# A change to a kernel

A Trainium2 kernel in Tile for eight cores. Each change is traced through the code before it is run; then its result is given, and at the end why.

## The reference

~~~python
import numpy as np
import jax
import jax.numpy as jnp
def _softmax(x, axis=-1):
    return jax.nn.softmax(x, axis=axis)
def _gelu(x):
    return jax.nn.gelu(x, approximate=True)
def _silu(x):
    return jax.nn.silu(x)
def _sigmoid(x):
    return jax.nn.sigmoid(x)
def _layernorm(x, axis=-1, eps=1e-05):
    m = jnp.mean(x, axis=axis, keepdims=True)
    v = jnp.var(x, axis=axis, keepdims=True)
    return (x - m) / jnp.sqrt(v + eps)
def _scatter_add(tgt, idx, src, axis=0):
    return tgt.at[idx].add(src)
def _segment_sum(src, seg, n):
    return jax.ops.segment_sum(src, seg, n)
kernel_name = 'mk_adj_resnorm_d2_adj_r2_a782b7'
def setup_float32(seed: int=0):
    np.random.seed(seed)
    _w = jnp.asarray
    def _rec_inputs():
        import jax
        import jax.numpy as jnp
        _gk = jax.random.key(0)
        x = -0.0002928 + 1 * jax.random.normal(jax.random.fold_in(_gk, 1), (2048, 512), jnp.float32)
        _a = jax.random.bernoulli(jax.random.fold_in(_gk, 2), 0.00390625, (2048, 2048))
        _af = _a.astype(jnp.float32)
        adj = _af
        return (x, adj)
    x, adj = _rec_inputs()
    def _L0_gnn_setup():
        import jax, jax.numpy as jnp
        import numpy as np
        N = 2048
        D_IN = 512
        H = 16
        DH = D_IN // H
        ALPHA = 0.2
        MASK_VAL = -65500.0
        key = jax.random.key(0)
        ks = jax.random.split(key, 7)
        x = jax.random.normal(ks[0], (N, D_IN), dtype=jnp.float32)
        adj = jax.random.randint(ks[1], (N, N), 0, 2).astype(jnp.float32)
        s = 1.0 / np.sqrt(D_IN)
        W_seq = jax.random.normal(ks[2], (D_IN, D_IN), dtype=jnp.float32) * s
        a1 = jax.random.normal(ks[3], (DH,), dtype=jnp.float32) / np.sqrt(DH)
        a2 = jax.random.normal(ks[4], (DH,), dtype=jnp.float32) / np.sqrt(DH)
        W_out = jax.random.normal(ks[5], (D_IN, D_IN), dtype=jnp.float32) * s
        b_out = jax.random.normal(ks[6], (D_IN,), dtype=jnp.float32) * 0.01
        return {'x': x, 'adj': adj, 'W_seq': W_seq, 'a1': a1, 'a2': a2, 'W_out': W_out, 'b_out': b_out}
    _L0_gnn_all = _L0_gnn_setup()
    _L0_gnn_in = {k: v for k, v in _L0_gnn_all.items() if k in ('W_seq', 'a1', 'a2', 'W_out', 'b_out')}
    del _L0_gnn_all
    def _L1_gnn_setup():
        import jax, jax.numpy as jnp
        import numpy as np
        N = 4096
        D = 512
        def adjacent_mat(adj):
            adj = adj + jnp.eye(adj.shape[0], dtype=adj.dtype)
            deg = jnp.sum(adj, axis=1)
            dinv = jnp.where(deg > 0, deg ** (-0.5), 0.0).astype(adj.dtype)
            return dinv[:, None] * adj * dinv[None, :]
        key = jax.random.key(0)
        k1, k2 = jax.random.split(key)
        x = jax.random.normal(k1, (N, D), dtype=jnp.float32)
        Coefficient2 = 1e-08 * jnp.ones((N, N), dtype=jnp.float32)
        A = jax.random.uniform(k2, (N, N), dtype=jnp.float32)
        return {'x': x, 'Coefficient2': Coefficient2, 'A': A}
    _L1_gnn_all = _L1_gnn_setup()
    _L1_gnn_in = {k: v for k, v in _L1_gnn_all.items() if k in ()}
    del _L1_gnn_all
    return {'x': x, 'adj': adj, 'L0_gnn_W_seq': _L0_gnn_in['W_seq'], 'L0_gnn_a1': _L0_gnn_in['a1'], 'L0_gnn_a2': _L0_gnn_in['a2'], 'L0_gnn_W_out': _L0_gnn_in['W_out'], 'L0_gnn_b_out': _L0_gnn_in['b_out']}
def reference_float32(x, adj, L0_gnn_W_seq, L0_gnn_a1, L0_gnn_a2, L0_gnn_W_out, L0_gnn_b_out):
    import jax
    import jax.numpy as jnp
    def _L0_gnn_ref(x, adj, W_seq, a1, a2, W_out, b_out):
        import jax, jax.numpy as jnp
        import numpy as np
        N = 2048
        D_IN = 512
        H = 16
        DH = D_IN // H
        ALPHA = 0.2
        MASK_VAL = -65500.0
        seq = (x @ W_seq).reshape(N, H, DH)
        score1 = jnp.einsum('nhd,d->hn', seq, a1)
        score2 = jnp.einsum('nhd,d->hn', seq, a2)
        scores = score1[:, :, None] + score2[:, None, :]
        scores = jax.nn.leaky_relu(scores, negative_slope=ALPHA)
        scores = scores + (1.0 - adj)[None, :, :] * MASK_VAL
        attn = jax.nn.softmax(scores, axis=-1)
        hidden = jnp.einsum('hij,jhd->ihd', attn, seq).reshape(N, D_IN)
        hidden = hidden @ W_out + b_out
        return jax.nn.elu(hidden)
    def _L1_gnn_ref(x, Coefficient2, A):
        import jax, jax.numpy as jnp
        import numpy as np
        N = 4096
        D = 512
        def adjacent_mat(adj):
            adj = adj + jnp.eye(adj.shape[0], dtype=adj.dtype)
            deg = jnp.sum(adj, axis=1)
            dinv = jnp.where(deg > 0, deg ** (-0.5), 0.0).astype(adj.dtype)
            return dinv[:, None] * adj * dinv[None, :]
        A_c = jax.lax.stop_gradient(A)
        adj = adjacent_mat((A_c + A_c.T) * 0.5)
        y = Coefficient2 @ adj
        y = y @ x
        return y
    x = _layernorm(x + _L0_gnn_ref(x, adj, L0_gnn_W_seq, L0_gnn_a1, L0_gnn_a2, L0_gnn_W_out, L0_gnn_b_out), axis=-1)
    x = _layernorm(x + _L1_gnn_ref(x, adj, adj), axis=-1)
    return x
_drawn_inputs = setup_float32
def setup_float32(seed=0):
    import zlib
    import numpy as np
    out = dict(_drawn_inputs(seed))
    spreads = {}
    factors = {}
    for name, (base, spread) in spreads.items():
        noise = np.random.default_rng([zlib.crc32(name.encode()), seed]).standard_normal(out[name].shape)
        drawn = base * np.exp(spread * noise) if base else spread * noise
        out[name] = jnp.asarray(drawn.astype(out[name].dtype))
    for name, factor in factors.items():
        out[name] = (out[name] * factor).astype(out[name].dtype)
    return out
def setup_inputs():
    return {k: jnp.asarray(v).astype(jnp.bfloat16) for k, v in setup_float32(0).items()}
def reference(**inputs):
    out = reference_float32(**{k: v.astype(jnp.float32) for k, v in inputs.items()})
    return jax.tree.map(lambda v: v.astype(jnp.bfloat16), out)
~~~

## The kernel

This version passes the check below.

~~~python
import math
from contextlib import ExitStack
from concourse import mybir
import concourse.bass as bass
from concourse.masks import make_identity
from concourse.replica_groups import get_cc_xor_peer_info
BF = mybir.dt.bfloat16
F32 = mybir.dt.float32
ALU = mybir.AluOpType
ACTF = mybir.ActivationFunctionType
AX = mybir.AxisListType
N, D, H, DH = 2048, 512, 16, 32
R = 256
JT = 16
HE = 9
HA = H - HE
NP = 4
HV = DH + 1
VW = H * HV
HW = HE * HV + 1
GROUPS = [list(range(8))]
LN_EPS = 1e-5
CLAMP = 24.5
S2MAX = 30.0
FAR = 1048576.0
ITILES = ((0, 96), (96, 96), (192, 64))
NC = 4
CW = D // NC
def input_shard_spec():
    return {}
def kernel(tc, ins, outs):
    nc = tc.nc
    x_in, adj = ins["x"], ins["adj"]
    w_in, a1_in, a2_in = ins["L0_gnn_W_seq"], ins["L0_gnn_a1"], ins["L0_gnn_a2"]
    wo_in, b_in = ins["L0_gnn_W_out"], ins["L0_gnn_b_out"]
    out = outs[0]
    with ExitStack() as ctx:
        cst = ctx.enter_context(tc.tile_pool(name="cst", bufs=1))
        wk = ctx.enter_context(tc.tile_pool(name="wk", bufs=2))
        ps = ctx.enter_context(tc.tile_pool(name="ps", bufs=5, space=bass.MemoryType.PSUM))
        ap_ = ctx.enter_context(tc.tile_pool(name="ap_", bufs=1, space=bass.MemoryType.PSUM))
        sh = ctx.enter_context(tc.tile_pool(name="sh", bufs=1))
        big = ctx.enter_context(tc.tile_pool(name="big", bufs=2))
        ctx.enter_context(tc.manual_schedule())
        V, A, G, P = nc.vector, nc.scalar, nc.gpsimd, nc.tensor
        def bank(shape, dt, name):
            return ps.tile(shape, dt, name=name, tag="bank")
        def held(i, shape, dt, name):
            return ap_.tile(shape, dt, name=name, tag=f"att{i}")
        x_sb = cst.tile([128, 2, D], BF, name="x_sb")
        w_sb = cst.tile([128, 4, D], BF, name="w_sb")
        wo_sb = cst.tile([128, 4, D], BF, name="wo_sb")
        ar = cst.tile([128, 3, N], BF, name="ar")
        ac = cst.tile([128, JT, R], BF, name="ac")
        a12 = cst.tile([128, 2, DH], BF, name="a12")
        b_bc = cst.tile([128, D], BF, name="b_bc")
        nc.sync.dma_start(a12[:, 0, :], a1_in[:].partition_broadcast(128))
        nc.sync.dma_start(a12[:, 1, :], a2_in[:].partition_broadcast(128))
        for i in range(2):
            A.dma_start(w_sb[:, 2 * i:2 * i + 2], w_in.rearrange("(k p) f -> p k f", p=128)[:, 2 * i:2 * i + 2])
        pid = nc.sync.partition_id()
        nc.sync.dma_start(x_sb[:], x_in[bass.ds(pid * R, R), :].rearrange("(t p) f -> p t f", p=128))
        for q, (lo, n) in enumerate(ITILES):
            nc.sync.dma_start(ar[0:n, q, :], adj[bass.ds(pid * R + lo, n), :])
        zero = cst.tile([128, 512], BF, name="zero")
        V.memset(zero[:], 0.0)
        warm = bank([128, 512], F32, "warm")
        def keep_warm(n, w=512):
            for _ in range(n):
                P.matmul(warm[:, 0:w], zero[:, 0:128], zero[:, 0:w], start=True, stop=True)
        keep_warm(6)
        tiny = cst.tile([128, 1], F32, name="tiny")
        A.activation(tiny[:], zero[:, 0:1], ACTF.Exp)
        ident = cst.tile([128, 128], BF, name="ident")
        make_identity(nc, ident[:])
        ident2 = cst.tile([128, 128], BF, name="ident2")
        ones = cst.tile([128, 128], BF, name="ones")
        V.memset(ones[:], 1.0)
        eps = cst.tile([128, 1], F32, name="eps")
        V.memset(eps[:], LN_EPS)
        mhalf = cst.tile([128, 2], F32, name="mhalf")
        V.memset(mhalf[:], -0.5)
        wa = cst.tile([128, 4, 112], BF, name="wa")
        V.memset(wa[:], 0.0)
        mr = sh.tile([128, 3, N], BF, name="mr", tag="b")
        V.memset(mr[64:96, 2, :], 0.0)
        V.tensor_scalar(out=ident2[:], in0=ident[:], scalar1=2.0, scalar2=None, op0=ALU.mult)
        dg = cst.tile([128, 3, HE, 96], BF, name="dg")
        G.memset(dg[64:96, 2], 0.0)
        G.memset(dg[96:112], -1.0)
        G.affine_select(out=dg[96:112].rearrange("p q h i -> p q h i"), in_=dg[96:112], compare_op=ALU.is_equal, fill=0.0, base=0,
                        pattern=[[0, 3], [-1, HE], [0, 96]], channel_multiplier=1)
        dm = cst.tile([128, DH], BF, name="dm")
        bm = cst.tile([128, 4], BF, name="bm")
        with nc.allow_low_precision("sums of an identity"):
            V.tensor_reduce(out=dm[:], in_=ident[:].rearrange("p (g d) -> p d g", d=DH), axis=AX.X, op=ALU.add)
            V.tensor_reduce(out=bm[:], in_=ident[:].rearrange("p (g d) -> p g d", d=DH), axis=AX.X, op=ALU.add)
        ad = cst.tile([128, 2, DH], BF, name="ad")
        V.tensor_tensor(out=ad[:], in0=a12[:], in1=dm[:].unsqueeze(1).to_broadcast([128, 2, DH]), op=ALU.mult)
        acol = cst.tile([128, 2], F32, name="acol")
        V.tensor_reduce(out=acol[:], in_=ad[:], axis=AX.X, op=ALU.add)
        blk = cst.tile([128, 2, 4], BF, name="blk")
        V.tensor_tensor(out=blk[:], in0=acol[:].unsqueeze(2).to_broadcast([128, 2, 4]), in1=bm[:].unsqueeze(1).to_broadcast([128, 2, 4]), op=ALU.mult)
        wT = cst.tile([128, 4, 4, 128], BF, name="wT")
        pw = [bank([128, 2, 4, 128], BF, f"pw{i}") for i in range(2)]
        for k in range(4):
            for c in range(4):
                P.transpose(pw[k // 2][:, k % 2, c, :], w_sb[:, k, c * 128:(c + 1) * 128], ident[:])
        A.copy(wT[:, 0:2], pw[0][:])
        V.tensor_copy(wT[:, 2:4], pw[1][:])
        xT = cst.tile([128, 4, R], BF, name="xT")
        px = [bank([128, 2, R], BF, f"px{i}") for i in range(2)]
        for k in range(4):
            for t in range(2):
                P.transpose(px[k // 2][:, k % 2, t * 128:(t + 1) * 128], x_sb[:, t, k * 128:(k + 1) * 128], ident[:])
        A.copy(xT[:, 0:2], px[0][:])
        V.tensor_copy(xT[:, 2:4], px[1][:])
        pwa = bank([128, 4, 2, H], F32, "pwa")
        for k in range(4):
            for c in range(4):
                P.matmul(pwa[:, k, :, 4 * c:4 * c + 4], wT[:, k, c, :], blk[:], start=True, stop=True, skip_group_check=True)
        V.tensor_copy(wa[:, :, 96:112], pwa[:, :, 1, :])
        V.tensor_copy(wa[:, :, HA:H], pwa[:, :, 0, 0:HE])
        V.tensor_copy(wa[:, :, 0:HA], pwa[:, :, 0, HE:H])
        s1w = cst.tile([128, 4, H], BF, name="s1w")
        A.copy(s1w[:], pwa[:, :, 0, :])
        seq = [held(0, [128, D], F32, "seq0"), None]
        sc = held(2, [128, 2, H], F32, "sc")
        def project(t, ks):
            for k in ks:
                P.matmul(seq[t][:], xT[:, k, t * 128:(t + 1) * 128], w_sb[:, k, :], start=(k == 0), stop=(k == 3))
        project(0, (0, 1))
        for t in range(2):
            for k in range(4):
                P.matmul(sc[:, t, :], xT[:, k, t * 128:(t + 1) * 128], wa[:, k, 96:112], start=(k == 0), stop=(k == 3), skip_group_check=True)
        sT_ps = bank([112, R], F32, "sT_ps")
        for k in range(4):
            P.matmul(sT_ps[:], wa[:, k, :], xT[:, k, :], start=(k == 0), stop=(k == 3))
        pc = bank([128, 3, HE], F32, "pc")
        for q, (lo, n) in enumerate(ITILES):
            for k in range(4):
                P.matmul(pc[0:n, q, :], xT[:, k, lo:lo + n], wa[:, k, HA:H], start=(k == 0), stop=(k == 3), skip_group_check=True)
        project(0, (2, 3))
        rm = cst.tile([128, 3], F32, name="rm")
        V.memset(rm[:], 1.0)
        rd_ = cst.tile([128, 3, 96], BF, name="rd_")
        eb = cst.tile([128, 3, HE], BF, name="eb")
        V.memset(eb[:], 0.0)
        def row_max(q):
            n = ITILES[q][1]
            V.tensor_scalar(out=mr[0:n, q, :], in0=ar[0:n, q, :], scalar1=-3e38, scalar2=None, op0=ALU.max, op1=ALU.max, accum_out=rm[0:n, q:q + 1])
        def row_mask(q):
            n = ITILES[q][1]
            V.tensor_scalar(out=mr[0:n, q, :], in0=ar[0:n, q, :], scalar1=rm[0:n, q:q + 1], scalar2=None, op0=ALU.is_equal)
        arT = cst.tile([128, JT, R], BF, name="arT")
        mT = cst.tile([128, JT, R], BF, name="mT")
        rmb = cst.tile([128, R], BF, name="rmb")
        ebc = cst.tile([128, HA, R], BF, name="ebc")
        def transpose_group(j4):
            pm = bank([128, 4, R], BF, "pm")
            for q, (lo, n) in enumerate(ITILES):
                for g in range(4):
                    jb = j4 * 4 + g
                    P.transpose(pm[:, g, lo:lo + n], ar[0:n, q, jb * 128:(jb + 1) * 128], ident[0:n, 0:n])
            A.copy(arT[:, j4 * 4:j4 * 4 + 4, :], pm[:])
        def mask_group(j4, odd):
            js = slice(j4 * 4 + odd, j4 * 4 + 4, 2)
            V.tensor_tensor(out=mT[:, js, :], in0=arT[:, js, :], in1=rmb[:].unsqueeze(1).to_broadcast([128, 2, R]), op=ALU.is_equal)
        row_max(0)
        row_max(1)
        rT = cst.tile([128, R], BF, name="rT")
        eT = cst.tile([HA, R], BF, name="eT")
        mine_f = cst.tile([128, 2, VW // 2], F32, name="mine_f")
        every_f = sh.tile([128, 2, 8, VW // 2], F32, name="every_f", tag="a")
        mine_r = cst.tile([128, 2, H], F32, name="mine_r")
        every_r = cst.tile([128, 8, 2, H], F32, name="every_r")
        mine = mine_f[:].bitcast(BF)
        every = every_f[:].bitcast(BF)
        mv = mine[:].rearrange("p t (h c) -> p t h c", c=HV)
        e1 = cst.tile([128, 2, H], F32, name="e1")
        rb = cst.tile([128, 2, H], BF, name="rb")
        mine2 = cst.tile([128, 2, HW], BF, name="mine2")
        every2 = cst.tile([128, 2, 8, HW], BF, name="every2")
        s2m = cst.tile([128, 2], F32, name="s2m")
        s2q = cst.tile([128, H], F32, name="s2q")
        less = cst.tile([1, 1], BF, name="less")
        V.memset(less[:], -float(N))
        cm = tc.collective(replica_groups=GROUPS, shared_outs=[mr[96:112, q] for q in range(3)] + [every_r[:]] + [t_[:, t] for t_ in (every_f, every2) for t in range(2)], sems=6)
        cc = cm.__enter__()
        A.activation(rT[96:112], sT_ps[96:112], ACTF.Exp, scale=-0.8)
        rinc = 0
        for q in range(3):
            rinc += cc.remote_dma_broadcast_einops(mr[96:112, q].rearrange("p (r i) -> p r i", r=8), rT[96:112], remote_sem=cc.sems[2], repeat="R p f -> S p R f")
        cc.wait_inc(cc.sems[2], rinc, acquire=[mr[96:112, q] for q in range(3)])
        A.activation(mine_r[:], sc[:], ACTF.Exp, scale=-0.8)
        inc = cc.remote_dma_broadcast_einops(every_r[:].rearrange("p r t h -> p r (t h)"), mine_r[:].rearrange("p t h -> p (t h)"), remote_sem=cc.sems[5], repeat="R p f -> S p R f")
        cc.wait_inc(cc.sems[5], inc, acquire=[every_r[:]])
        A.activation(e1[:], sc[:], ACTF.Exp)
        A.copy(mv[:, :, :, DH:HV], e1[:].unsqueeze(3))
        for q, (lo, n) in enumerate(ITILES):
            A.activation(eb[0:n, q], pc[0:n, q, :], ACTF.Exp, scale=0.8)
        A.activation(eT[:], sT_ps[0:HA], ACTF.Exp, scale=0.8)
        V.tensor_scalar(out=eb[:], in0=eb[:], scalar1=math.exp(CLAMP), scalar2=None, op0=ALU.min)
        def values(t):
            V.tensor_tensor(out=mv[:, t, :, 0:DH], in0=seq[t][:].rearrange("p (h d) -> p h d", d=DH),
                            in1=e1[:, t].unsqueeze(2).to_broadcast([128, H, DH]), op=ALU.mult)
        def spread_e(q):
            n = ITILES[q][1]
            G.affine_select(out=dg[0:n, q, :, 0:n], in_=eb[0:n, q].unsqueeze(2).to_broadcast([n, HE, n]), compare_op=ALU.is_equal,
                            fill=0.0, base=0, pattern=[[0, HE], [-1, n]], channel_multiplier=1)
        def send_values(t):
            inc = cc.remote_dma_broadcast_einops(every_f[:, t], mine_f[:, t], remote_sem=cc.sems[t], repeat="R p f -> S p R f")
            cc.wait_inc(cc.sems[t], inc, acquire=[every_f[:, t]])
        def send_products(t):
            G.tensor_tensor(out=mine2[:, t, 0:HE * HV].rearrange("p (h c) -> p h c", c=HV), in0=mv[:, t, 0:HE, :], in1=rb[:, t, 0:HE].unsqueeze(2).to_broadcast([128, HE, HV]), op=ALU.mult)
            inc = cc.remote_dma_broadcast_einops(every2[:, t], mine2[:, t], remote_sem=cc.sems[3 + t], repeat="R p f -> S p R f")
            cc.wait_inc(cc.sems[3 + t], inc, acquire=[every2[:, t]])
        V.tensor_scalar(out=eT[:], in0=eT[:], scalar1=math.exp(CLAMP), scalar2=None, op0=ALU.min)
        values(0)
        A.activation(rb[:], sc[:], ACTF.Exp, scale=-0.8)
        for t in range(2):
            A.activation(s2q[:], sc[:, t, :], ACTF.Square, accum_out=s2m[:, t:t + 1])
        spread_e(0)
        send_values(0)
        spread_e(1)
        spread_e(2)
        G.tensor_scalar(out=s2m[:], in0=s2m[:], scalar1=S2MAX * S2MAX, scalar2=FAR, op0=ALU.is_gt, op1=ALU.mult)
        G.tensor_scalar(out=mine2[:, :, HE * HV:], in0=s2m[:].unsqueeze(2).to_broadcast([128, 2, HW - HE * HV]), scalar1=1.0, scalar2=None, op0=ALU.add)
        send_products(0)
        row_max(2)
        for q, (lo, n) in enumerate(ITILES):
            V.tensor_scalar(out=rd_[0:n, q, 0:n], in0=ident[0:n, 0:n], scalar1=rm[0:n, q:q + 1], scalar2=None, op0=ALU.mult)
        row_mask(0)
        row_mask(1)
        row_mask(2)
        att = [held(i, [128, 512], F32, f"att{i}") for i in range(3)]
        transpose_group(0)
        for h in range(0, HA, 2):
            w = min(2, HA - h)
            pe = bank([128, 2, R], F32, "pe")
            for g in range(w):
                P.matmul(pe[:, g, :], ident[0:HA, h + g:h + g + 1].to_broadcast([HA, 128]), eT[:], start=True, stop=True)
            A.copy(ebc[:, h:h + w, :], pe[:, 0:w, :])
        def spread_max():
            prm = bank([128, R], F32, "prm")
            for q, (lo, n) in enumerate(ITILES):
                P.matmul(prm[:, lo:lo + n], ones[0:n, :], rd_[0:n, q, 0:n], start=True, stop=True, skip_group_check=True)
            return prm
        def acc(t, h):
            p = h + HA - 1 if h < HE else h - HE
            return att[t][:, p * HV:(p + 1) * HV] if h < 15 else att[2][:, t * HV:(t + 1) * HV]
        pp = [None] * JT
        LATE = [[0], [1, 2], [3], [4, 5], [], [6], [7], [8], [9], [10], [11], [12, 13], [14], [15], [], []]
        def where(s):
            t_, r_ = s // 8, s % 8
            return t_, r_, 2 * r_ + t_
        def masks(s, q):
            lo, n = ITILES[q]
            jb = where(s)[2]
            cuts = (0, 5, HE) if n == 96 else (0, 8, HE)
            for h0, h1 in zip(cuts, cuts[1:]):
                pm = bank([128, 512], F32, "pmask")
                P.matmul(pm[:, 0:(h1 - h0) * n], mr[0:112, q, jb * 128:(jb + 1) * 128], dg[0:112, q, h0:h1, 0:n], start=True, stop=True)
                A.activation(pp[s][:, h0:h1, lo:lo + n], pm[:, 0:(h1 - h0) * n].rearrange("p (h i) -> p h i", i=n), ACTF.Relu)
        def split(s):
            return H - (3 if s == 1 else 2 if s in (0, JT - 1) else NP)
        us = [None] * JT
        def factors(s, before_last=()):
            t_, r_, jb = where(s)
            us[s] = u_ = big.tile([128, HA, R], BF, name="u")
            for h in list(range(split(s), H)) + list(range(HE, split(s))):
                for f in before_last if h == split(s) - 1 else ():
                    f()
                V.tensor_scalar(out=u_[:, h - HE, :], in0=ebc[:, h - HE, :], scalar1=every_r[:, r_, t_, h:h + 1], scalar2=None, op0=ALU.max)
        def products(s):
            cut, u_, jb = split(s), us[s], where(s)[2]
            for lo, hi, eng in ((cut, H, G), (HE, cut, V)):
                eng.tensor_tensor(out=pp[s][:, lo:hi, :], in0=u_[:, lo - HE:hi - HE, :],
                                  in1=mT[:, jb, :].unsqueeze(1).to_broadcast([128, hi - lo, R]), op=ALU.mult)
        def others(s, between=()):
            factors(s)
            for f in between:
                f()
            products(s)
        def av(s, t, heads):
            t_, r_, jb = where(s)
            for h in heads:
                P.matmul(acc(t, h), pp[s][:, h, t * 128:(t + 1) * 128], every[:, t_, r_, h * HV:(h + 1) * HV], start=False, stop=(s == JT - 1), skip_group_check=True)
        def av2(s, t):
            P.matmul(att[t][:, (HA - 1) * HV:15 * HV + 1], mT[:, where(s)[2], t * 128:(t + 1) * 128], every2[:, s // 8, s % 8, 0:HE * HV + 1], start=False, stop=False, skip_group_check=True)
        sT = ac
        far = cst.tile([128, 1], F32, name="far")
        far_s = cst.tile([128, 3], BF, name="far_s")
        small = cst.tile([1, R], BF, name="small")
        flag = cst.tile([1, 1], mybir.dt.int32, name="flag")
        pf = []
        def far_rows():
            V.tensor_tensor(out=small[:], in0=rmb[0:1, :], in1=rmb[0:1, :], op=ALU.mult)
            V.tensor_scalar(out=small[:], in0=small[:], scalar1=0.25, scalar2=None, op0=ALU.is_lt)
            for t in range(2):
                P.matmul(att[t][:, 15 * HV:15 * HV + 1], small[:, t * 128:(t + 1) * 128], less[:], start=False, stop=False, skip_group_check=True)
            V.tensor_reduce(out=far[:], in_=every2[:, :, :, HE * HV:HE * HV + 1], axis=AX.XYZ, op=ALU.max)
            V.tensor_scalar(out=far_s[:, 2:3], in0=far[:], scalar1=2.0, scalar2=None, op0=ALU.is_gt)
        def far_b():
            for t in range(2):
                V.tensor_scalar(out=far_s[:, t:t + 1], in0=att[t][:, 15 * HV:15 * HV + 1], scalar1=-0.5, scalar2=None, op0=ALU.is_lt)
        def far_c():
            pf.append(bank([1, 1], F32, "pf"))
            for i in range(3):
                P.matmul(pf[0][:], far_s[:, i:i + 1], ones[:, 0:1], start=(i == 0), stop=(i == 2))
        def sym(j0, j1, eng):
            eng.tensor_tensor(out=sT[:, j0:j1], in0=arT[:, j0:j1], in1=ac[:, j0:j1], op=ALU.add)
        dgr = []
        def degree(t):
            for jb in range(JT):
                P.matmul(dgr[0][:, t:t + 1], sT[:, jb, t * 128:(t + 1) * 128], ones[:, 0:1], start=(jb == 0), stop=(jb == JT - 1), skip_group_check=True)
        pp[0] = big.tile([128, H, R], BF, name="p")
        transpose_group(1)
        seq[1] = bank([128, D], F32, "seq1")
        project(1, range(4))
        seq_sb = wk.tile([128, D], F32, name="qq")
        A.copy(seq_sb[:], seq[1][:])
        seq[1] = seq_sb
        prm = spread_max()
        A.copy(rmb[:], prm[:])
        masks(0, 0)
        masks(0, 1)
        masks(0, 2)
        mask_group(0, 0)
        for i in range(3):
            P.matmul(att[i][:], ident[:], zero[:], start=True, stop=False, skip_group_check=True)
        others(0)
        pp[1] = big.tile([128, H, R], BF, name="p")
        masks(1, 0)
        masks(1, 1)
        between = {1: (lambda: values(1),)}
        for s, g, odd in ((0, 1, 0), (2, 2, 0), (4, 3, 0), (3, 0, 1), (5, 1, 1), (7, 2, 1), (9, 3, 1)):
            between[s] = (lambda g=g, odd=odd: mask_group(g, odd),)
        for s, j0, j1 in ((6, 0, 2), (8, 2, 4), (10, 4, 7), (11, 7, 10), (12, 10, 13), (13, 13, 16)):
            between[s] = (lambda j0=j0, j1=j1: sym(j0, j1, V),)
        for s in range(JT):
            if 0 < s < JT - 1:
                pp[s + 1] = big.tile([128, H, R], BF, name="p")
                masks(s + 1, 0)
            if s == JT - 2:
                factors(JT - 1, (far_b,))
            for t in range(2 if s < JT - 1 else 0):
                av(s, t, range(HE, H))
            if 0 < s < JT - 1:
                masks(s + 1, 1)
            if s == JT - 2:
                far_c()
            for t in range(2):
                if t == 1 and s + 1 < JT:
                    masks(s + 1, 2)
                for sl in LATE[s]:
                    av2(sl, t)
                av(s, t, range(HE) if s < JT - 1 else (*range(HE, H), *range(HE)))
            if s in (0, 1):
                transpose_group(2 + s)
            if s < JT - 2:
                others(s + 1, between.get(s, ()))
            elif s == JT - 2:
                products(JT - 1)
                V.tensor_copy(flag[:], pf[0][:])
            if s == 1:
                send_values(1)
                send_products(1)
                cm.__exit__(None, None, None)
            if s == 2:
                V.memset(ac[0:1, 0, 0:2], 0.0)
                nc.sync.dma_start(ac[:], adj[:, bass.ds(pid * R, R)].rearrange("(k p) i -> p k i", p=128))
                for dst, src, n in ((0, HE * DH, (15 - HE) * DH), ((15 - HE) * DH, 0, HE * DH), (15 * DH, 15 * DH, DH)):
                    while n:
                        m = min(n, 128 - dst % 128)
                        nc.sync.dma_start(wo_sb[dst % 128:dst % 128 + m, dst // 128, :], wo_in[src:src + m, :])
                        dst, src, n = dst + m, src + m, n - m
                nc.sync.dma_start(b_bc[:], b_in[:].partition_broadcast(128))
            if s == JT - 3:
                far_rows()
        dgr.append(bank([128, 2], F32, "dgr"))
        nfar = nc.values_load(flag[0:1, 0:1], min_val=0, max_val=1024)
        hb = cst.tile([128, 2, D], BF, name="hb")
        hT = cst.tile([128, 4, R], BF, name="hT")
        with tc.If(nfar > 0):
            vall = every_f[:].bitcast(BF).rearrange("p t r f -> p (t r f)")[:, 0:JT * VW].rearrange("p (j h c) -> p j h c", h=H, c=HV)
            s2T = every2[:].bitcast(F32).rearrange("p t r f -> p (t r f)")[0:H, 0:N]
            e = mr[:].bitcast(F32).rearrange("p q f -> p (q f)")[:, 0:N]
            am = ar[:].bitcast(F32).rearrange("p q f -> p (q f)")[:, 0:N]
            ad_n = ar[:].rearrange("p q f -> p (q f)")[:, 2 * N:3 * N]
            pn, pT = pp[JT - 1][:].rearrange("p h i -> p (h i)")[:, 0:N], pp[JT - 1][:].rearrange("p h i -> p (h i)")[:, N:2 * N].rearrange("p (j i) -> p j i", i=128)
            nd = cst.tile([128, 2 * H, HV], F32, name="nd")
            xb, xbT = wT[:, 0].rearrange("p k i -> p (k i)"), wT[:, 1]
            s1s = cst.tile([128, 2 * H], F32, name="s1s")
            idf = cst.tile([H, H], F32, name="idf")
            sel = cst.tile([H, 128], F32, name="sel")
            mx = cst.tile([128, 1], F32, name="mx")
            V.tensor_copy(idf[:], ident[0:H, 0:H])
            V.memset(vall[:, :, :, DH:HV], 1.0)
            wb = [bank([128, 512], F32, f"wb{i}") for i in range(3)]
            ps1 = wb[0][:, 0:2 * H].rearrange("p (t h) -> p t h", t=2)
            for t in range(2):
                for k in range(4):
                    P.matmul(ps1[:, t, :], xT[:, k, t * 128:(t + 1) * 128], s1w[:, k, :], start=(k == 0), stop=(k == 3), skip_group_check=True)
            V.tensor_copy(s1s[:], wb[0][:, 0:2 * H])
            with tc.For_i(0, JT, 1) as j:
                nc.sync.dma_start(xb, x_in[bass.ds(j * 128, 128), :])
                pxb = wb[0][:].bitcast(BF)[:, 0:512].rearrange("p (k i) -> p k i", k=4)
                for k in range(4):
                    P.transpose(pxb[:, k, :], xb[:, k * 128:(k + 1) * 128], ident[:])
                V.tensor_copy(xbT, pxb)
                pv, ps2 = wb[1], wb[2][0:H, 0:128]
                for k in range(4):
                    P.matmul(pv[:], xbT[:, k, :], w_sb[:, k, :], start=(k == 0), stop=(k == 3))
                for k in range(4):
                    P.matmul(ps2, wa[:, k, 96:112], xbT[:, k, :], start=(k == 0), stop=(k == 3))
                V.tensor_copy(vall[:, bass.ds(j, 1), :, 0:DH], pv[:].rearrange("p (o h d) -> p o h d", o=1, d=DH))
                V.tensor_copy(s2T[:, bass.ds(j * 128, 128)], ps2)
            with tc.For_i(0, 2, 1) as t:
                nc.sync.dma_start(ad_n, adj[bass.ds(pid * R + t * 128, 128), :])
                V.tensor_scalar(out=am, in0=ad_n, scalar1=1.0, scalar2=65500.0, op0=ALU.subtract, op1=ALU.mult)
                with tc.For_i(0, H, 1) as h:
                    V.tensor_copy(sel[:], idf[:, bass.ds(h, 1)].to_broadcast([H, 128]))
                    for c in range(4):
                        pe = wb[c % 2]
                        P.matmul(pe[:], sel[:], s2T[:, c * 512:(c + 1) * 512], start=True, stop=True)
                        V.tensor_scalar(out=e[:, c * 512:(c + 1) * 512], in0=pe[:], scalar1=s1s[:, bass.ds(t * H + h, 1)], scalar2=None, op0=ALU.add)
                    V.scalar_tensor_tensor(out=e, in0=e, scalar=0.2, in1=e, op0=ALU.mult, op1=ALU.max)
                    V.tensor_tensor(out=e, in0=e, in1=am, op=ALU.add)
                    V.tensor_reduce(out=mx[:], in_=e, axis=AX.X, op=ALU.max)
                    V.tensor_scalar(out=mx[:], in0=mx[:], scalar1=-1.0, scalar2=None, op0=ALU.mult)
                    A.activation(pn, e, ACTF.Exp, bias=mx[:])
                    for g in range(2):
                        ppT = wb[g][:].bitcast(BF).rearrange("p (j i) -> p j i", i=128)
                        for i in range(8):
                            P.transpose(ppT[:, i, :], pn[:, (8 * g + i) * 128:(8 * g + i + 1) * 128], ident[:])
                        V.tensor_copy(pT[:, 8 * g:8 * g + 8, :], ppT)
                    po = wb[2][:, 0:HV]
                    for jb in range(JT):
                        P.matmul(po, pT[:, jb, :], vall[:, jb, bass.ds(h, 1), :].rearrange("p o c -> p (o c)"), start=(jb == 0), stop=(jb == JT - 1))
                    V.tensor_copy(nd[:, bass.ds(t * H + h, 1), :], po.unsqueeze(1))
            for t in range(2):
                for h0, n, dst in ((HE, 15 - HE, att[t][:, 0:(15 - HE) * HV]), (0, HE, att[t][:, (15 - HE) * HV:15 * HV]), (15, 1, att[2][:, t * HV:(t + 1) * HV])):
                    V.tensor_copy(dst.rearrange("p (h c) -> p h c", c=HV), nd[:, t * H + h0:t * H + h0 + n, :])
        def norm_stats(st, between=()):
            mv_ = wk.tile([128, 2], F32, name="mv_")
            for f in between[:1]:
                f()
            V.bn_aggr(out=mv_[:], in_=st[:].rearrange("p c s -> p (c s)"))
            rstd = wk.tile([128, 1], F32, name="rstd")
            rs = wk.tile([128, 1], F32, name="rs")
            for f in between[1:]:
                f()
            V.tensor_scalar(out=rs[:], in0=mv_[:, 1:2], scalar1=LN_EPS, scalar2=None, op0=ALU.add)
            G.tensor_tensor(out=rstd[:], in0=rs[:], in1=mhalf[:, 0:1], op=ALU.pow)
            return mv_[:, 0:1], rstd[:]
        xs = cst.tile([128, 2, D], BF, name="xs")
        deg = cst.tile([128, 2], F32, name="deg")
        pos = cst.tile([128, 2], F32, name="pos")
        dinv = cst.tile([128, 2], F32, name="dinv")
        hdinv = cst.tile([128, 2], F32, name="hdinv")
        ph = [bank([128, 2, 128], BF, f"ph0{k}") for k in range(2)]
        ys = [[bank([128, 256], F32, f"y0{c}") for c in range(2)], None]
        recs = [wk.tile([128, 15], F32, name="rec") for _ in range(2)]
        rec2 = wk.tile([128, 2], F32, name="rec2")
        hv = [att[t][:, 0:15 * HV].rearrange("p (h c) -> p h c", c=HV) for t in range(2)]
        hv2 = att[2][:, 0:2 * HV].rearrange("p (t c) -> p t c", c=HV)
        def scale(t, p0, p1):
            V.tensor_tensor(out=hb[:, t, p0 * DH:p1 * DH].rearrange("p (h d) -> p h d", d=DH), in0=hv[t][:, p0:p1, 0:DH],
                            in1=recs[t][:, p0:p1].unsqueeze(2).to_broadcast([128, p1 - p0, DH]), op=ALU.mult)
        V.reciprocal(recs[0][:].unsqueeze(2), hv[0][:, :, DH:HV])
        V.reciprocal(rec2[:].unsqueeze(2), hv2[:, :, DH:HV])
        scale(0, 0, 8)
        V.tensor_tensor(out=hb[:, :, 15 * DH:D], in0=hv2[:, :, 0:DH], in1=rec2[:].unsqueeze(2).to_broadcast([128, 2, DH]), op=ALU.mult)
        scale(0, 8, 15)
        V.reciprocal(recs[1][:].unsqueeze(2), hv[1][:, :, DH:HV])
        scale(1, 0, 15)
        def hidden_0():
            for k in range(4):
                P.transpose(ph[k // 2][:, k % 2, :], hb[:, 0, k * 128:(k + 1) * 128], ident[:])
                if k % 2:
                    A.copy(hT[:, k - 1:k + 1, 0:128], ph[k // 2][:])
        def hidden_1():
            ph1 = bank([128, 4, 128], BF, "ph1")
            for k in range(4):
                P.transpose(ph1[:, k, :], hb[:, 1, k * 128:(k + 1) * 128], ident[:])
            A.copy(hT[:, :, 128:256], ph1[:])
        HALF = (slice(0, 256), slice(256, 512))
        def bias(t):
            for c, f in enumerate(HALF):
                P.matmul(ys[t][c][:], ident[:], b_bc[:, f], start=True, stop=False)
        def project_out(t, c):
            for k in range(4):
                P.matmul(ys[t][c][:], hT[:, k, t * 128:(t + 1) * 128], wo_sb[:, k, HALF[c]], start=False, stop=(k == 3))
        warm = ys[0][1]
        hidden_0()
        bias(0)
        ys[1] = [held(c, [128, 256], F32, f"y1{c}") for c in range(2)]
        project_out(0, 0)
        project_out(0, 1)
        degree(0)
        degree(1)
        bias(1)
        xa = sh.tile([128, 2, 8, D], BF, name="xa", tag="a")
        qq = [wk.tile([128, D], F32, name="qq") for _ in range(2)]
        tn = [wk.tile([128, D], F32, name="tn") for _ in range(2)]
        xd = cst.tile([128, 2, D], BF, name="xd")
        stat = [None, None]
        def elu_max(t, c):
            f = HALF[c]
            V.scalar_tensor_tensor(out=qq[t][:, f], in0=ys[t][c][:], scalar=0.0, in1=x_sb[:, t, f], op0=ALU.max, op1=ALU.add)
        def elu_exp(t, c):
            A.activation(tn[t][:, HALF[c]], ys[t][c][:], ACTF.Exp)
        def degrees(i):
            if i == 0:
                V.tensor_scalar(out=deg[:], in0=dgr[0][:], scalar1=0.5, scalar2=1.0, op0=ALU.mult, op1=ALU.add)
            elif i == 1:
                V.tensor_scalar(out=pos[:], in0=deg[:], scalar1=0.0, scalar2=None, op0=ALU.is_gt)
                V.tensor_scalar(out=hdinv[:], in0=deg[:], scalar1=1e-30, scalar2=None, op0=ALU.max)
                G.tensor_tensor(out=dinv[:], in0=hdinv[:], in1=mhalf[:], op=ALU.pow)
            elif i == 2:
                V.tensor_tensor(out=dinv[:], in0=dinv[:], in1=pos[:], op=ALU.mult)
            elif i == 3:
                V.tensor_scalar(out=hdinv[:], in0=dinv[:], scalar1=0.5, scalar2=None, op0=ALU.mult)
        def elu_min(t):
            st = wk.tile([128, 2, 6], F32, name="st")
            for c, f in enumerate(HALF):
                V.scalar_tensor_tensor(out=qq[t][:, f], in0=tn[t][:, f], scalar=1.0, in1=qq[t][:, f], op0=ALU.min, op1=ALU.add)
                if t == 0:
                    degrees(c)
            for c, f in enumerate(HALF):
                V.bn_stats(out=st[:, c], in_=qq[t][:, f])
            stat[t] = norm_stats(st, (lambda: None, lambda: degrees(2)) if t == 0 else ())
        def centre(t):
            nb = wk.tile([128, 1], F32, name="nb")
            V.tensor_scalar(out=tn[t][:], in0=qq[t][:], scalar1=stat[t][0], scalar2=dinv[:, t:t + 1], op0=ALU.subtract, op1=ALU.mult)
            return nb
        with tc.collective(replica_groups=GROUPS, shared_outs=[xa[:, t, :, f] for t in range(2) for f in HALF], sems=4) as cc:
            def send(t):
                for c, f in enumerate(HALF):
                    V.tensor_scalar(out=xs[:, t, f], in0=tn[t][:, f], scalar1=stat[t][1], scalar2=None, op0=ALU.mult)
                    inc = cc.remote_dma_broadcast_einops(xa[:, t, :, f], xs[:, t, f], remote_sem=cc.sems[2 * t + c], repeat="R p f -> S p R f")
                    cc.wait_inc(cc.sems[2 * t + c], inc, acquire=[xa[:, t, :, f]])
            def first_norm(t, nb):
                V.scalar_tensor_tensor(out=nb[:], in0=stat[t][0], scalar=-1.0, in1=stat[t][1], op0=ALU.mult, op1=ALU.mult)
                for c, f in enumerate(HALF):
                    A.activation(yps[t][c][:], qq[t][:, f], ACTF.Identity, bias=nb[:], scale=stat[t][1])
            elu_max(0, 0)
            elu_exp(0, 0)
            elu_max(0, 1)
            elu_exp(0, 1)
            hidden_1()
            project_out(1, 0)
            project_out(1, 1)
            warm = bank([128, 512], F32, "warm2")
            keep_warm(8)
            zp = [[bank([128, 256], F32, f"zp{it}{h}") for h in range(2)] for it in range(2)]
            for it in range(2):
                for h in range(2):
                    P.matmul(zp[it][h][:], ident[:], zero[:, 0:256], start=True, stop=False, skip_group_check=True)
            for c in range(2):
                elu_exp(1, c)
            elu_min(0)
            yps = [[held(2, [128, 256], F32, "yp00"), bank([128, 256], F32, "yp01")], None]
            nb = centre(0)
            send(0)
            degrees(3)
            first_norm(0, nb)
            for c in range(2):
                elu_max(1, c)
            elu_min(1)
            yps[1] = [held(c, [128, 256], F32, f"yp1{c}") for c in range(2)]
            nb = centre(1)
            send(1)
            first_norm(1, nb)
        for t in range(2):
            V.tensor_scalar(out=xd[:, t, :], in0=xs[:, t, :], scalar1=dinv[:, t:t + 1], scalar2=None, op0=ALU.mult)
        A.activation(tiny[:], zero[:, 0:1], ACTF.Sqrt)
        z = cst.tile([128, NC, 2, CW], BF, name="z")
        za = sh.tile([128, NC, 8, 2, CW], BF, name="za", tag="b")
        def gemm1(t, it, c0, w, last):
            for r in range(8):
                P.matmul(zp[it][c0 // 2][:, c0 % 2 * CW:c0 % 2 * CW + w], sT[:, 2 * r + t, it * 128:(it + 1) * 128], xa[:, t, r, c0 * CW:c0 * CW + w], start=False, stop=(last and r == 7), skip_group_check=True)
        for h in range(2):
            for it in range(2):
                gemm1(0, it, 2 * h, 256, False)
        with tc.collective(replica_groups=GROUPS, shared_outs=[za[:, c] for c in range(NC)], sems=NC) as cc:
            for c in (0, 2, 1, 3):
                f = slice(c * CW, (c + 1) * CW)
                for it in range(2):
                    gemm1(1, it, c, CW, True)
                    V.scalar_tensor_tensor(out=z[:, c, it, :], in0=zp[it][c // 2][:, c % 2 * CW:(c % 2 + 1) * CW], scalar=hdinv[:, it:it + 1], in1=xd[:, it, f], op0=ALU.mult, op1=ALU.add)
                inc = cc.remote_dma_broadcast_einops(za[:, c], z[:, c], remote_sem=cc.sems[c], repeat="R p t f -> S p R t f")
                cc.wait_inc(cc.sems[c], inc, acquire=[za[:, c]])
        o = cst.tile([128, 2, D], BF, name="o")
        oa = sh.tile([128, 2, 8, D], BF, name="oa", tag="a")
        def gemm2(t, c):
            f = slice(c % 2 * CW, (c % 2 + 1) * CW)
            for jb in range(JT):
                P.matmul(yps[t][c // 2][:, f], arT[:, jb, t * 128:(t + 1) * 128], za[:, c, jb // 2, jb % 2, :],
                         start=False, stop=(jb == JT - 1), skip_group_check=True)
        ov = out.rearrange("(r t p) f -> p t r f", t=2, p=128)
        PIECES = (HALF, HALF)
        with tc.collective(replica_groups=GROUPS, shared_outs=[oa[:, t, :, f] for t in range(2) for f in PIECES[t]], sems=4) as cc:
            sts = [wk.tile([128, 2, 6], F32, name="st") for _ in range(2)]
            def second_norm(t):
                mv_ = wk.tile([128, 2], F32, name="mv_")
                sd = wk.tile([128, 1], F32, name="sd")
                rstd = wk.tile([128, 1], F32, name="rstd")
                V.bn_aggr(out=mv_[:], in_=sts[t][:].rearrange("p c s -> p (c s)"))
                A.activation(sd[:], mv_[:, 1:2], ACTF.Sqrt, bias=eps[:])
                V.tensor_scalar(out=qq[t][:, HALF[0]], in0=yps[t][0][:], scalar1=mv_[:, 0:1], scalar2=None, op0=ALU.subtract)
                V.reciprocal(rstd[:], sd[:])
                A.activation(o[:, t, HALF[0]], qq[t][:, HALF[0]], ACTF.Copy, scale=rstd[:])
                V.tensor_scalar(out=o[:, t, HALF[1]], in0=yps[t][1][:], scalar1=mv_[:, 0:1], scalar2=rstd[:], op0=ALU.subtract, op1=ALU.mult)
                for arm in tc.SwitchCoreId([mybir.EngineType.Pool], n=128):
                    rank = arm.logical % 8
                    if not rank and not t:
                        cc.wait_entry_barrier(synchronizes=[oa[:, u, :, f] for u in range(2) for f in PIECES[u]])
                    for c, f in enumerate(PIECES[t]):
                        sem = cc.sems[2 * t + c]
                        if rank:
                            to = get_cc_xor_peer_info(arm.logical, rank, node_id_4=arm.node_id_4)
                            cc.remote_dma(oa[:, t, rank, f], o[:, t, f], remote_sem=sem, pid=to.peer_pid,
                                          routing_id=to.peer_routing_id, dma_engine_mask=to.peer_dma_mask)
                        else:
                            inc = sum(bin(get_cc_xor_peer_info(arm.logical + k, k, node_id_4=arm.node_id_4).peer_dma_mask).count("1") for k in range(1, 8))
                            cc.wait_inc(sem, inc, acquire=[oa[:, t, :, f]])
            for t, c in ((0, 0), (1, 0), (0, 2), (0, 1), (0, 3), (1, 2), (1, 1), (1, 3)):
                gemm2(t, c)
                if c % 2:
                    V.bn_stats(out=sts[t][:, c // 2], in_=yps[t][c // 2][:])
                if c == 3:
                    second_norm(t)
            with tc.If(pid < 1):
                for t in range(2):
                    nc.sync.dma_start(ov[:, t, 0], o[:, t])
                    for f in PIECES[t]:
                        nc.sync.dma_start(ov[:, t, 1:, f], oa[:, t, 1:, f])
~~~

## The check

Each version is built for the chip and then run in the instruction-level simulator with its race detector on. The run must end, and the outputs must be finite and agree with the reference within bounds. A version can fail by a data race, a semaphore race, a deadlock, NaN or inf, wrong values, a read of memory that it has not written, or a refusal by the build. The simulator fills memory that was never written with NaN and refuses most reads of bytes that still belong to an earlier tile. Tile gives a tile its slot at its first write; tiles of one tag take their slots in the order in which the code first writes them, while other ready work may be reordered; a deadlock over slots is found when the kernel is built.

## Change 1, to the kernel above

~~~diff
--- before.py
+++ after.py
@@ -285,7 +285,7 @@
         def av(s, t, heads):
             t_, r_, jb = where(s)
             for h in heads:
-                P.matmul(acc(t, h), pp[s][:, h, t * 128:(t + 1) * 128], every[:, t_, r_, h * HV:(h + 1) * HV], start=False, stop=(s == JT - 1), skip_group_check=True)
+                P.matmul(acc(t, h), pp[s][:, h, t * 128:(t + 1) * 128], every[:, t_, r_, h * HV:(h + 1) * HV], start=(s == 0), stop=(s == JT - 1), skip_group_check=True)
         def av2(s, t):
             P.matmul(att[t][:, (HA - 1) * HV:15 * HV + 1], mT[:, where(s)[2], t * 128:(t + 1) * 128], every2[:, s // 8, s % 8, 0:HE * HV + 1], start=False, stop=False, skip_group_check=True)
         sT = ac
@@ -327,8 +327,8 @@
         masks(0, 1)
         masks(0, 2)
         mask_group(0, 0)
-        for i in range(3):
-            P.matmul(att[i][:], ident[:], zero[:], start=True, stop=False, skip_group_check=True)
+        for t in range(2):
+            P.matmul(att[t][:, 15 * HV:15 * HV + 1], ident[:], zero[:, 0:1], start=True, stop=False, skip_group_check=True)
         others(0)
         pp[1] = big.tile([128, H, R], BF, name="p")
         masks(1, 0)
@@ -353,9 +353,12 @@
             for t in range(2):
                 if t == 1 and s + 1 < JT:
                     masks(s + 1, 2)
-                for sl in LATE[s]:
-                    av2(sl, t)
+                if s:
+                    for sl in LATE[s]:
+                        av2(sl, t)
                 av(s, t, range(HE) if s < JT - 1 else (*range(HE, H), *range(HE)))
+                if s == 0:
+                    av2(0, t)
             if s in (0, 1):
                 transpose_group(2 + s)
             if s < JT - 2:
~~~

### Trace

1. The diff, hunk by hunk.
 - Hunk 1: in `av`, `start=False` becomes `start=(s == 0)`. It touches the PSUM tiles `att[0]`, `att[1]`, `att[2]` (tags att0 to att2, one bank each), with 33-column outputs.
 - Hunk 2: the three matmuls that wrote zeros over all 512 columns of each `att[i]` go. In their place are two matmuls of one column, 495, in `att[0]` and `att[1]`. `att[2]` gets none.
 - Hunk 3: at s = 0 `av2(0, t)` moves from before the low-head `av` to after it. Other trips keep their order. No semaphore, SBUF tile or pool tag changes.

2. Columns first. `acc` uses `p = h + HA - 1 if h < HE else h - HE`, with HA = 7 and HE = 9. Heads 9..14 take p = 0..5, columns 0..197. Heads 0..8 take p = 6..14, columns 198..494. Head 15 goes to `att[2]`, columns 0..32 for t = 0 and 33..65 for t = 1. `av2` writes `(HA - 1) * HV:15 * HV + 1`, which is 198..495. Column 495 is the neighbour count.

3. Is every column that is read later also written, now that the zero fill is gone? Columns 0..494 of `att[0]` and `att[1]` receive a start matmul at s = 0, and 495 gets the new matmul. Columns 0..65 of `att[2]` get one from head 15. The readers `hv`, `hv2` and `far_b` stay within 0..494, 0..65 and 495. Columns 496..511 have no reader. No unwritten read arises.

4. Is the new operand legal? `zero[:, 0:1]` is bf16 SBUF [128, 1], memset early, and the output is [128, 1] fp32 inside one bank. `ident` is the 128 by 128 stationary operand. It is legal.

5. Do the slots still come free? `att[0]` follows `seq0`, whose reader is `values(0)`; `att[2]` follows `sc`, whose readers are the ScalarE Exp and Square calls. All of those come before the loop in code and none depends on `att`. The first write of `att[2]` is now `av(0, 0, ...)` at head 15, later than before, and later is harmless to the earlier tile. No cycle appears.

6. Does moving `av2(0, t)` create a wait that cannot end? It reads `mT[:, 0]` from `mask_group(0, 0)` and `every2[:, 0, 0]`, whose `send_products(0)` stands before the loop. The collective exit at s = 1 is after it as before. Nothing it needs depends on the later matmuls, so it ends.

7. What does a start flag do to the other columns of the bank? The Trainium skill's PSUM page states that such a matmul clears the written bits of the whole 2 KiB bank on the quadrants it writes, not the data, and then sets the bits of its own columns. A matmul without the flag adds where the bit is set and overwrites where it is clear. All outputs here cover 128 partitions, so all four quadrants are cleared each time.

8. Trip s = 0, `att[0]`, in the PE's program order; the skill's TensorE page gives matmuls start and completion in program order.
 - The new matmul sets the bit of column 495, data 0.
 - `av(0, 0, range(HE, H))`: head 9 clears the bank and sets 0..32; head 10 clears again and sets 33..65; this goes on to head 14, after which only 165..197 have bits. The data of 0..164 stays.
 - `av(0, 0, range(HE))`: head 0 clears the bank and sets 198..230; this repeats to head 8, after which only 462..494 have bits.
 - `av2(0, 0)` with start=False on 198..495: columns 462..494 add. Columns 198..461 have clear bits, so their block-0 sums are replaced by the `av2` product. Column 495 is replaced too, but its old value was 0.

9. Is the data lost in 198..461 needed? `masks` builds `Relu` terms for heads 0..8, and `av2` adds the other branch, the products held in `every2`. Their sum forms the leaky-ReLU weight. For heads 0..7 the Relu part of block jb = 0 disappears. Head 8 keeps its part. The finding is a loss of terms, with no error raised.

10. Trip s = 1. `where(1)` gives t_ = 0, r_ = 1, jb = 2. `av(1, 0, range(HE, H))` has start=False. Columns 0..197 have clear bits after head 0 of the previous trip, so heads 9..14 overwrite and lose all of block 0, numerator and denominator alike. For heads 0..8, `av2(0, 0)` set the bits of 198..495, and later additions are right.

11. `att[2]`: head 15 with t = 0 sets 0..32, then head 15 with t = 1 clears the bank and sets 33..65. At s = 1 the t = 0 columns are overwritten and the t = 1 columns add. So head 15 loses block 0 for t = 0 only. `att[1]` repeats steps 8 to 10.

12. A middle trip, s = 7, and the last, s = 15: start is False, all used bits are set, and sums accumulate. Nothing restores block 0.

13. Might the exact fallback under `tc.If(nfar > 0)` repair it? `far_b` tests column 495 below -0.5. That column has its full count: 0 replaced by `av2(0)`, then added by the 15 later `av2` calls and by `less`. The missing sums do not reach it, so the fallback is not started by the loss.

14. How large is the error? Each row has about 2048/256 = 8 neighbours, so block 0 with its 128 columns holds 0.5 of them on average; about 39 percent of rows have at least one there. For those rows heads 9..14 normalise over the remaining neighbours, since both sums of a ratio miss the same term. A weight near 1/8 shifts, on values of unit size, by more than a tenth in those columns. `W_out` mixes that into all 512 outputs, before an input of unit size is added and normalised. Several percent in many rows is well above bf16 rounding.

15. Can a denominator become zero? A row whose only neighbours lie in 0..127 would leave heads 9..14 a zero in `hv[t][:, :, DH:HV]`, and `V.reciprocal` with the product would yield NaN. Expected such rows: 2048 × (e^-7.5 − e^-8), about 0.4. It depends on the draw of `adj`, so it is possible rather than certain. Rows with no neighbour keep 1920 columns and stay finite.

16. Weighing. Ordering, slots and operands hold. The loss of block 0 in heads 9..14, of the Relu part in heads 0..7 and of head 15 for t = 0 occurs on every schedule, because the repeated start flags clear the whole bank. Finite wrong values are the forecast; NaN from an empty row comes second, at around one chance in three.

Verdict before the run: it gives wrong values (chance of passing: 4 in 100).

### Result

The version gave wrong values.

~~~text
AssertionError: relative error 2.627527e-01 > 2e-2
assert 0.2627527195686006 < 0.02
~~~

## Trying a fix

Steps 8, 10 and 11 found it: `start=(s == 0)` repeats bank clears, so block-0 sums vanish, giving relative error 2.627527e-01 against 2e-2. Each bank needs one start, issued first: column 495 supplies it for `att[0]` and `att[1]`, head 15 with t = 0 for `att[2]`.

~~~diff
--- before.py
+++ after.py
@@ -286,5 +286,5 @@
             t_, r_, jb = where(s)
             for h in heads:
-                P.matmul(acc(t, h), pp[s][:, h, t * 128:(t + 1) * 128], every[:, t_, r_, h * HV:(h + 1) * HV], start=(s == 0), stop=(s == JT - 1), skip_group_check=True)
+                P.matmul(acc(t, h), pp[s][:, h, t * 128:(t + 1) * 128], every[:, t_, r_, h * HV:(h + 1) * HV], start=(s == 0 and t == 0 and h == 15), stop=(s == JT - 1), skip_group_check=True)
         def av2(s, t):
             P.matmul(att[t][:, (HA - 1) * HV:15 * HV + 1], mT[:, where(s)[2], t * 128:(t + 1) * 128], every2[:, s // 8, s % 8, 0:HE * HV + 1], start=False, stop=False, skip_group_check=True)
~~~

Each bank is cleared once, before its first sums. At s = 0 every head then overwrites its own clear columns and sets their bits, so `av2(0, t)` and all later blocks add; column 495 starts at 0. The risk is that the unflagged first writes depend on bits over stale or NaN data, and on PE program order between disjoint columns. Both hold under the bank-wide clear and the manual schedule, so a pass is expected. Chance of passing: 93 in 100.

The patched version gave wrong values.

~~~text
AssertionError: relative error 2.512633e-01 > 2e-2
assert 0.251263261437563 < 0.02
~~~

### A second try, on top of the first

The first cause was real and its fault is gone; the fault it hid gives 2.512633e-01. `yps[0][0]` is `held(2, [128, 256], F32, "yp00")`, the slot of `att[2]`. `first_norm` seeds its 256 columns from ScalarE, which sets no written bits, and `gemm2` adds with `start=False`. The removed fill had set all 512 bits of that bank. Now head 15 sets only 0..65, so `gemm2` overwrites the seed in 66..255. `yp10` and `yp11` follow `y10` and `y11`, whose `bias` matmuls set 0..255; the bank behind `yp01` is untouched. Change 1 set this off by giving `att[2]` no fill. A repair needs a flagged TensorE write over 0..255 of that bank before the seed. In place of head 15's start it serves both uses and adds nothing to the later path.

~~~diff
--- before.py
+++ after.py
@@ -286,5 +286,5 @@
             t_, r_, jb = where(s)
             for h in heads:
-                P.matmul(acc(t, h), pp[s][:, h, t * 128:(t + 1) * 128], every[:, t_, r_, h * HV:(h + 1) * HV], start=(s == 0 and t == 0 and h == 15), stop=(s == JT - 1), skip_group_check=True)
+                P.matmul(acc(t, h), pp[s][:, h, t * 128:(t + 1) * 128], every[:, t_, r_, h * HV:(h + 1) * HV], start=False, stop=(s == JT - 1), skip_group_check=True)
         def av2(s, t):
             P.matmul(att[t][:, (HA - 1) * HV:15 * HV + 1], mT[:, where(s)[2], t * 128:(t + 1) * 128], every2[:, s // 8, s % 8, 0:HE * HV + 1], start=False, stop=False, skip_group_check=True)
@@ -330,4 +330,5 @@
         for t in range(2):
             P.matmul(att[t][:, 15 * HV:15 * HV + 1], ident[:], zero[:, 0:1], start=True, stop=False, skip_group_check=True)
+        P.matmul(att[2][:, 0:256], ident[:], zero[:, 0:256], start=True, stop=False, skip_group_check=True)
         others(0)
         pp[1] = big.tile([128, H, R], BF, name="p")
~~~

Head 15 adds onto zeros, and bits 0..255 of the third bank stay set until `gemm2` adds onto the ScalarE seed, since no start flag touches that bank between. `att[0]` and `att[1]` keep the single-column start. The new matmul waits only for the readers of `sc`, as the old fill did, so no new slot wait appears. What remains is an unseen dependence on bits in columns 256..511, and no printed user of those tags' later tiles reaches them. Chance of passing: 95 in 100.

The patched version passed the check.

The pass confirms the two lines together: one start per bank, and bits 0..255 of the `att[2]` bank set before the seed (not run on a chip). Neither was tested alone against the failing version. It cures, giving up half the fill saved in `att[2]`. "needs a flagged TensorE write" is too strong: any matmul over those columns sets their bits; the flag here replaces head 15's.

## Why change 1 failed

Two faults share one rule, from the PSUM page: a matmul with the first flag clears the written bits, not the data, of its whole bank on the quadrants it writes, and one without it overwrites wherever the bit is clear. The old fill of `att[i]` protected `av` and `av2`, since every bit was set once over zero data.

The second fault rests on two more parts of that page. ScalarE and VectorE writes neither set nor clear the bits, and the bits belong to the physical bank, so they outlive the tile. The old fill therefore also prepared the bank for a later tile: the seed that `first_norm` writes was kept by bits left from `att[2]`. Once those were missing, `gemm2` replaced the first layer's normalised rows in 190 columns of row tile t = 0, and the second norm worked on what was left.

The page reports this clearing as measured on trn2, with wrong sums and no error, so a chip would be harmed too (not run).

The trace in hindsight. Steps 7 and 8 decided the first fault: the whole-bank clear, then the trip s = 0 run head by head. Step 3 asked whether every column read later had been written, and looked no further than the readers of the `att` tiles. The question left out was who relies on the bits after those tiles are gone; `yps[0][0]`, in the slot of `att[2]`, does.

The NaN estimate of step 15 holds: 2048 × (e^-7.5 − e^-8) is about 0.45. The result settles that doubt for these inputs, since the check reported a finite relative error. Step 14's "Several percent" cannot be judged by the 26 percent of the first message, because both faults were present then, and the second alone gave 25 percent. The metric is not printed. The patched version does not have the zero-denominator risk of step 15, because block 0 stays in its sums.

To carry over. When a zero fill of a PSUM bank is removed, or replaced by start flags on the matmuls that follow, list the bits left set after every flagged matmul. Each one clears the whole bank on its quadrants, so earlier groups' next unflagged matmul overwrites their sums. Carry the list on to later tiles of the same slot: one that ScalarE or VectorE seeds with values other than 0 and an unflagged matmul adds to needs its bits set by the last flagged matmul into that bank on its quadrants or by a matmul after it.
